# A change to a kernel

A Trainium2 kernel in raw Bass. Each change is traced through the code before it is run; then its result is given, and at the end why.

## The inputs

From the reference program:

~~~python
kernel_name = 'mk_conv_seq_d2_conv_nhwc256_r4_d6868b'
~~~

The reference program's inputs, by name, type and shape:

~~~text
x: float32 [1, 64, 64, 64]
L0_conv_sin_i: float32 [1, 64, 16]
L0_conv_cos_i: float32 [1, 64, 16]
L0_conv_sin_j: float32 [1, 64, 16]
L0_conv_cos_j: float32 [1, 64, 16]
L0_conv_gia: float32 [64]
L0_conv_bia: float32 [64]
L0_conv_gib: float32 [64]
L0_conv_bib: float32 [64]
L0_conv_Wq_i: float32 [64, 64]
L0_conv_Wkv_i: float32 [64, 128]
L0_conv_Wo_i: float32 [64, 64]
L0_conv_bo_i: float32 [64]
L0_conv_gja: float32 [64]
L0_conv_bja: float32 [64]
L0_conv_gjb: float32 [64]
L0_conv_bjb: float32 [64]
L0_conv_Wq_j: float32 [64, 64]
L0_conv_Wkv_j: float32 [64, 128]
L0_conv_Wo_j: float32 [64, 64]
L0_conv_bo_j: float32 [64]
L1_conv_ln1_w: float32 [64]
L1_conv_ln1_b: float32 [64]
L1_conv_in_proj_w: float32 [328, 64]
L1_conv_conv_w: float32 [192, 4]
L1_conv_conv_b: float32 [192]
L1_conv_dt_bias: float32 [8]
L1_conv_A_log: float32 [8]
L1_conv_D_param: float32 [8]
L1_conv_ssm_norm_w: float32 [128]
L1_conv_out_proj_w: float32 [64, 128]
L1_conv_ff_g: float32 [64]
L1_conv_ff_v: float32 [64, 64]
L1_conv_ff_b: float32 [64]
L1_conv_ln2_w: float32 [64]
L1_conv_ln2_b: float32 [64]
L1_conv_fc1_g: float32 [64]
L1_conv_fc1_v: float32 [64, 64]
L1_conv_fc1_b: float32 [64]
L1_conv_fc2_g: float32 [64]
L1_conv_fc2_v: float32 [64, 64]
L1_conv_fc2_b: float32 [64]
~~~

## The kernel

This version passes the check below. Parts that the changes do not touch are left out, as marked.

~~~python
from contextlib import ExitStack
import numpy as np
import concourse.bass as bass
from concourse import mybir
F32 = mybir.dt.float32
ALU = mybir.AluOpType
ACT = mybir.ActivationFunctionType
AX = mybir.AxisListType.X
P = 128
GRID = 64
DIM = 64
HEADS, HD = 4, 16
SSM_H, SSM_P, STATE = 8, 16, 32
INNER = SSM_H * SSM_P
LN_EPS = 1e-5
TILES = GRID // 2
CT = 8
CHUNKS = TILES // CT
CW = CT * GRID
ATT_CHUNKS = 2 * CHUNKS
PAIRS = ATT_CHUNKS * CT // 2
ATT_STEPS = PAIRS + 6
CONSTS = dict(ident=P, swap_sign=1, head_mask=HEADS, v_mask=P, tri=GRID, tri_quarter=GRID,
              later=P, ident2=GRID, mean_bd=P, sp_mask=2)
PARAMS = dict(wqkv_j=5 * DIM, wqkv_i=5 * DIM, cos_j=GRID, sin_j=GRID, cos_i=GRID,
# ... lines 26 to 28 left out
COLS = dict(ga_j=1, ba_j=1, gb_j=1, bb_j=1, ga_i=1, ba_i=1, gb_i=1, bb_i=1, bo_j=1, bo_i=1, ln1_w=1,
            ln1_b=1, ln2_w=1, ln2_b=1, ff_g=1, ff_b=1, fc1_g=1, fc1_b=1, fc2_g=1, fc2_b=1, conv_bbc=1)
def offsets(widths):
    at, out = 0, {}
    for name, w in widths.items():
        out[name] = (at, at + w)
        at += w
    return out, at
FOLD_STEP = 6
def attention_uses():
    steps = {-1: [(k, 0) for k in ("kA", "kB", "qA", "qB", "v", "vt0", "vt1")]}
    for n in range(PAIRS):
        g, slot = divmod(n, 4)
        uses = []
# ... lines 43 to 50 left out
        steps[n] = uses
    for n in range(PAIRS, ATT_STEPS):
        steps[n] = [("wo", ATT_CHUNKS - 1)] if n == PAIRS + 3 else []
    return steps
OUT_LAG = 12
SSM_STEPS = TILES - CT + OUT_LAG + 8
def ssm_uses():
    before = [use for q in range(CHUNKS + 2) for use in (("ut", q - 2), ("xt", q)) if 0 <= use[1] < CHUNKS]
    before += [("bc", 0), ("z0", 0), ("z1", 0)] + [("xp", n) for n in range(TILES // 2)]
    steps = {}
    for m in range(SSM_STEPS):
        uses = []
        if m % CT == 2 and m // CT + 1 < CHUNKS:
            uses.append(("bc", m // CT + 1))
        if m % CT == 3 and m // CT + 1 < CHUNKS:
            uses += [("z0", m // CT + 1), ("z1", m // CT + 1)]
        for lag, kinds in {0: ("ms", "op"), 2: ("yo",), 4: ("ht",), 5: ("f1",), 6: ("f2",), 7: ("fo",)}.items():
            c, rest = divmod(m - OUT_LAG - lag, CT)
            if rest == 0 and 0 <= c < CHUNKS:
                uses += [(k, c) for k in kinds]
        steps[m] = uses
    return before, steps
def build(nc, x, consts, params, cols, out):
    co, n_consts = offsets(CONSTS)
# ... lines 75 to 83 left out
    turned = nc.dram_tensor("attention_j_turned", (GRID, GRID, DIM), F32, kind="Internal").ap()
    turned_w = turned.rearrange("i (u t j) c -> t i u (j c)", t=2, j=2)
    turned_r = turned.rearrange("(u t i) j c -> t i j u c", t=2, i=2)
    with ExitStack() as ctx:
        def sb(name, shape, where=ctx):
            return where.enter_context(nc.sbuf_tensor(name, shape, F32))
        def sem(name):
            return ctx.enter_context(nc.semaphore(name))
        bank = [ctx.enter_context(nc.psum_tensor(f"bank{b}", [P, CW], F32)) for b in range(8)]
        RING, SCORE, PT, OZ = bank[0:2], bank[2:4], bank[4:6], bank[6:8]
        DEC, YT, GB = bank[2:4], bank[4:6], bank[6:8]
# ... lines 95 to 97 left out
        def cst(name):
            return c_sb[:, co[name][0]:co[name][1]]
        def par(name):
            return p_sb[:, po[name][0]:po[name][1]]
        def col(name, a=0, b=P):
            return l_sb[a:b, lo[name][0]:lo[name][1]]
        eps_col = sb("eps_col", [P, 3])
        x_tok = sb("x_tok", [P, 16, 2 * DIM])
        back = sb("back", [P, 16, 2 * DIM])
# ... lines 107 to 114 left out
        y_t = sb("y_t", [P, 2, CHUNKS, CW])
# ... lines 116 to 127 left out
        nrm_g = sb("nrm_g", [P, 3])
        a_neg = sb("a_neg", [P, SSM_H])
# ... lines 130 to 150 left out
        ssm = ExitStack()
        u2 = sb("u2", [P, CHUNKS, CW], ssm)
        ut_a = sb("ut_a", [P, TILES, 2, GRID], ssm)
        ut_b = sb("ut_b", [P, TILES, 2, GRID], ssm)
        xv = sb("xv", [P, TILES, INNER], ssm)
        xth = sb("xth", [P, 2, 4, INNER], ssm)
        dt_all = sb("dt_all", [P, 9, TILES * SSM_H], ssm)
        b_c = sb("b_c", [P, 2, CW], ssm)
        b_s = sb("b_s", [2 * STATE, 2, CW], ssm)
        c_s = sb("c_s", [2 * STATE, 2, CW], ssm)
        z_s = sb("z_s", [P, 2, 2, CT, GRID], ssm)
        a_msk = sb("a_msk", [P, 2, SSM_H, GRID], ssm)
        dec = sb("dec", [P, 2, SSM_H, GRID], ssm)
        mix = sb("mix", [P, 2, SSM_H, GRID], ssm)
        g_m = sb("g_m", [P, 2, 4, GRID], ssm)
        dtx = sb("dtx", [P, 2, 4, SSM_H, 2, SSM_P], ssm)
        d_x = sb("d_x", [P, 2, 4, SSM_H, 2, SSM_P], ssm)
        y_g = sb("y_g", [P, 2, 2, CT, GRID], ssm)
        ssm.close()
        y_sq = y_t[:, 0, 0:2, :].rearrange("p h (t j) -> p h t j", j=GRID)
        y_n, y_o = y_t[:, 0, 2, :], y_t[:, 0, 3, :]
        h_t, f_1, f_2, rms_l = (back[:, 4 * k:4 * k + 4, :].rearrange("p u n -> p (u n)") for k in range(4))
        rms_r, z_th = y_t[:, 1, 0, :], y_t[:, 1, 1:3, :]
        consts_in = sem("consts_in")
        params_in = sem("params_in")
        cols_in = sem("cols_in")
# ... lines 177 to 195 left out
        a_ready = sem("a_ready")
# ... lines 197 to 235 left out
        xv_ready = sem("xv_ready")
        dtv_ready = sem("dtv_ready")
        dt_chain = sem("dt_chain")
        dt_act = sem("dt_act")
        dt_ready = sem("dt_ready")
        xth_ready = sem("xth_ready")
        xs_ready = sem("xs_ready")
        x_scaled = sem("x_scaled")
# ... lines 244 to 255 left out
        y_summed = sem("y_summed")
        gated = sem("gated")
        y_squared = sem("y_squared")
        rms_logged = sem("rms_logged")
        rms_ready = sem("rms_ready")
        y_normed = sem("y_normed")
        yo_ready = sem("yo_ready")
        z1_ready = sem("z1_ready")
        h_ready = sem("h_ready")
        f1_ready = sem("f1_ready")
        f2_ready = sem("f2_ready")
# ... lines 267 to 270 left out
        block = ctx.enter_context(nc.Block())
        def filled(eng, use):
            r = ring_at[use]
            eng.wait_ge(ring_filled, r + 1)
            return RING[r % 2]
        def drained(eng, use):
            kind, g = use
            signal, count = {
                "v": (v_duped, g + 1), "kA": (rotated, 4 * g + 1), "kB": (rotated, 4 * g + 2),
                "qA": (rotated, 4 * g + 3), "qB": (rotated, 4 * g + 4), "vt0": (v_ready, 2 * g + 1),
                "vt1": (v_ready, 2 * g + 2), "wo": (wo_biased, g + 1), "yt": (y_turned, g + 1),
                "xt": (x1_ready, g + 1), "ut": (u2_ready, g + 1), "bc": (bc_biased, g + 1),
                "z0": (z_ready, 2 * g + 1), "z1": (z_ready, 2 * g + 2), "xp": (dtv_ready, g + 1),
                "ms": (rms_logged, g + 1), "op": (y_normed, g + 1), "yo": (z1_ready, g + 1),
                "ht": (h_ready, g + 1), "f1": (f1_ready, g + 1), "f2": (f2_ready, g + 1),
                "fo": (o_added, g + 1), "fold": (w_out_ready, 1)}[kind]
            eng.wait_ge(signal, count)
        def x_of(layer, q):
            return x_tok[:, 4 * q:4 * q + 4, :].rearrange("p u n -> p (u n)")
        def groups(ap):
            return ap.rearrange("p (a c) -> p a c", c=DIM)
        def xn_cols(d, c, sp):
            if d == 0:
                flat = xn_t[:, :, :, :].rearrange("p t s (k r) -> p (t s) k r", r=2)
                return flat[:, :, CT * c:CT * c + CT, sp].rearrange("p i k -> p k i")
            return xn_t[:, CT * c:CT * c + CT, sp, :]
        def wide(ap, n=CT):
            return ap.unsqueeze(1).broadcast_to([ap.shape[0], n, ap.shape[1]])
        def deep(ap, n):
            return ap.unsqueeze(2).broadcast_to([ap.shape[0], ap.shape[1], n])
        HALVES = [(tau, ip) for tau in range(2) for ip in range(2)]
        def part_of(tile, q, tau, ip):
            return tile[64 * tau:64 * tau + 64, 4 * q:4 * q + 4, DIM * ip:DIM * ip + DIM]
        @block.sync
        def _(sp):
            for q in range(CHUNKS):
                for tau, ip in HALVES:
                    sp.dma_start(part_of(x_tok, q, tau, ip), x_v[tau, ip, :, 4 * q:4 * q + 4]).then_inc(x_in[q], 16)
                if q == 1:
                    sp.dma_start(c_sb[:, :], consts).then_inc(consts_in, 16)
            sp.dma_start(l_sb[:, :], cols).then_inc(cols_in, 16)
            late = po["w_xbc"][0]
            sp.dma_start(p_sb[:, :late], params[:, :late]).then_inc(params_in, 16)
            sp.dma_start(p_sb[:, late:], params[:, late:]).then_inc(late_in, 16)
            for g in range(CHUNKS):
                sp.wait_ge(y_turned, g + 1)
                for tau in range(2):
                    sp.dma_start(turned_w[tau, :, 4 * g:4 * g + 4],
                                 y_tok[64 * tau:64 * tau + 64, g, :].rearrange("p (u n) -> p u n", u=4)).then_inc(turned_out, 16)
            sp.wait_ge(turned_out, 32 * CHUNKS)
            for q in range(CHUNKS):
                for tau, ip in HALVES:
                    sp.dma_start(part_of(back, q, tau, ip), turned_r[tau, ip, :, 4 * q:4 * q + 4]).then_inc(back_in[q], 16)
            sp.wait_ge(u_starts, 3)
            for q in range(CHUNKS):
                sp.wait_ge(u2_ready, q + 1)
                for dst, half, shift in ((ut_a, 0, 0), (ut_a, 1, 1), (ut_b, 0, 2), (ut_b, 1, 3)):
                    for m in range(2):
                        src = u2[64 * m:64 * m + 64, q, :].rearrange("p (t j) -> p t j", j=GRID)
                        sp.dma_start(dst[64 * half:64 * half + 64, CT * q:CT * q + CT, m, shift:GRID],
                                     src[:, :, 0:GRID - shift]).then_inc(ut_in[q], 16)
            for q in range(CHUNKS):
                sp.wait_ge(o_added, q + 1)
                for tau, ip in HALVES:
                    sp.dma_start(out_v[tau, ip, :, 4 * q:4 * q + 4], part_of(x_tok, q, tau, ip)).then_inc(out_done, 16)
            sp.wait_ge(out_done, 64 * CHUNKS)
        @block.tensor
        def _(pe):
            def mm(dst, lhsT, rhs, start=True, stop=True):
                return pe.matmul(dst, lhsT, rhs, start=start, stop=stop, skip_group_check=True)
            pe.wait_ge(consts_in, 16)
            def turn(dst, src, last_sem=None):
                for k in range(4):
                    last = pe.transpose(dst[:, P * k:P * k + P], src[:, P * k:P * k + P], cst("ident"))
                return last
# ... lines 346 to 353 left out
            def take(use):
                r = ring_at[use]
                if r >= 2:
                    drained(pe, order[r - 2])
                return RING[r % 2]
            Q, RQ, K, V, RK = (slice(DIM * k, DIM * k + DIM) for k in range(5))
# ... lines 360 to 436 left out
            def ssm_use(use):
# ... lines 438 to 462 left out
                        last = mm(dst[:, w * k:w * k + w], ut_a[:, t, :, :].rearrange("p s j -> p (s j)"), w_xdt[:, :],
                                  start=False, stop=True)
                elif kind == "ms":
                    pe.wait_ge(y_squared, c + 1)
                    for hh in range(2):
                        last = mm(dst[:, :], cst("mean_bd"), y_sq[:, hh, :, :].rearrange("p t j -> p (t j)"),
                                  start=hh == 0, stop=hh == 1)
                elif kind == "op":
                    for hh in range(2):
                        last = mm(dst[:, :], w_ofd[:, hh, :, :].rearrange("p s c -> p (s c)"),
                                  y_g[:, c % 2, hh, :, :].rearrange("p t j -> p (t j)"), start=hh == 0, stop=hh == 1)
                elif kind == "yo":
                    pe.wait_ge(yo_ready, c + 1)
                    last = turn(dst, y_o)
                elif kind == "ht":
                    pe.wait_ge(ln_done, 2 * CHUNKS + c + 1)
                    last = turn(dst, xhat[:, c % 2, :])
                elif kind == "f1":
                    pe.wait_ge(h_ready, c + 1)
                    last = mm(dst[:, :], par("fc1_vt"), h_t)
                elif kind == "f2":
                    pe.wait_ge(f1_ready, c + 1)
                    last = mm(dst[:, :], par("fc2_vt"), f_1)
                elif kind == "fo":
                    pe.wait_ge(f2_ready, c + 1)
                    last = turn(dst, f_2)
                last.then_inc(ring_filled, 1)
            for use in ssm_before:
                if use == ("bc", 0):
# ... lines 492 to 534 left out
        def wait_ln_turned(eng, m):
            if m < CHUNKS:
                eng.wait_ge(ln_turned, m + 1)
            else:
                filled(eng, ("ut" if m < 2 * CHUNKS else "ht", m % CHUNKS))
        def ln_vector_a(v, m):
            src = x_of(m // CHUNKS, m % CHUNKS)
            v.tensor_reduce(ln_s[:, m, :], groups(src), AX, ALU.add).then_inc(ln_sum, 1)
            v.wait_ge(ln_sum, m + 1)
            v.tensor_scalar(ln_n[:, m, :], ln_s[:, m, :], -1.0 / DIM, None, ALU.mult).then_inc(ln_negmean, 1)
            v.wait_ge(ln_negmean, m + 1)
            v.tensor_tensor(groups(cen[:, m % 2, :]), groups(src), deep(ln_n[:, m, :], DIM), ALU.add).then_inc(ln_centred, 1)
        def ln_scalar_a(a, m):
            a.wait_ge(ln_centred, m + 1)
            if m >= 2:
                a.wait_ge(ln_var, m - 1)
            a.activation(sqr[:, m % 2, :], cen[:, m % 2, :], ACT.Square).then_inc(ln_squared, 1)
        def ln_vector_b(v, m):
            v.wait_ge(ln_squared, m + 1)
            v.tensor_reduce(ln_v[:, m, :], groups(sqr[:, m % 2, :]), AX, ALU.add).then_inc(ln_var, 1)
        def ln_scalar_b(a, m):
            a.wait_ge(ln_var, m + 1)
            a.activation(ln_l[:, m, :], ln_v[:, m, :], ACT.Ln, bias=eps_col[:, 0:1], scale=1.0 / DIM).then_inc(ln_log, 1)
            a.wait_ge(ln_log, m + 1)
            a.activation(ln_r[:, m, :], ln_l[:, m, :], ACT.Exp, scale=-0.5).then_inc(ln_rstd, 1)
        def ln_vector_c(v, m):
            v.wait_ge(ln_rstd, m + 1)
            if m >= 2:
                wait_ln_turned(v, m - 2)
            v.tensor_tensor(groups(xhat[:, m % 2, :]), groups(cen[:, m % 2, :]), deep(ln_r[:, m, :], DIM), ALU.mult)\
                .then_inc(ln_done, 1)
        @block.vector
        def _(v):
# ... lines 568 to 597 left out
            def late_scales():
                v.wait_ge(nrm_rs, 1)
                for k, n in enumerate(("ff", "fc1", "fc2")):
                    v.tensor_tensor(nrm_g[:, k:k + 1], nrm_r[:, k:k + 1], col(f"{n}_g"), ALU.mult).then_inc(nrm_ready, 1)
                v.wait_ge(a_exped, 1)
                v.tensor_scalar(a_neg[:, :], a_exp[:, :], -1.0, None, ALU.mult).then_inc(a_ready, 1)
# ... lines 604 to 681 left out
            def z_use(use):
                hh, c = int(use[0][1]), use[1]
                src = filled(v, use)
                v.wait_ge(z_tanh, 2 * c + hh + 1)
                if c >= 2:
                    v.wait_ge(gated, 2 * (c - 2) + 2)
                v.scalar_tensor_tensor(z_s[:, c % 2, hh, :, :].rearrange("p t j -> p (t j)"), z_th[:, hh, :], 1.0, src[:, :],
                                       ALU.add, ALU.mult).then_inc(z_ready, 1)
            def bc_silu(c):
                v.wait_ge(bc_tanh, c + 1)
                if c >= 2:
                    v.wait_ge(g_scored, 2 * (c - 2) + 2)
                for dst, rows, ready in ((b_s, slice(0, 64), b_ready), (c_s, slice(64, 128), c_ready)):
                    v.scalar_tensor_tensor(dst[:, c % 2, :], b_c[rows, 1, :], 1.0, b_c[rows, 0, :], ALU.add, ALU.mult)\
                        .then_inc(ready, 1)
            def x_silu(k):
                v.wait_ge(xth_ready, k + 1)
                at = xv[:, 4 * k:4 * k + 4, :].rearrange("p t n -> p (t n)")
                v.scalar_tensor_tensor(at, xth[:, k % 2, :, :].rearrange("p t n -> p (t n)"), 1.0, at, ALU.add, ALU.mult)\
                    .then_inc(xs_ready, 1)
            z_use(("z0", 0))
            z_use(("z1", 0))
            bc_silu(0)
            for n in range(TILES // 2):
                src = filled(v, ("xp", n))[:, 0:2 * (INNER + SSM_H)].rearrange("p (t w) -> p t w", t=2)
                v.tensor_tensor(xv[:, 2 * n:2 * n + 2, :], src[:, :, 0:INNER], wide(par("conv_bx"), 2), ALU.add).then_inc(xv_ready, 1)
                v.tensor_tensor(dt_all[:, 0, 2 * SSM_H * n:2 * SSM_H * (n + 1)].rearrange("p (t h) -> p t h", t=2),
                                src[:, :, INNER:INNER + SSM_H], wide(par("dt_bias"), 2), ALU.add).then_inc(dtv_ready, 1)
                if n % 2 and n >= 3:
                    x_silu(n // 2 - 1)
            x_silu(TILES // 4 - 1)
            D = [dt_all[:, k, :] for k in range(9)]
            v.wait_ge(dtv_ready, TILES // 2)
            v.scalar_tensor_tensor(D[1], D[0], -1.0, D[0], ALU.mult, ALU.max).then_inc(dt_chain, 1)
            v.wait_ge(dt_act, 1)
            v.tensor_scalar(D[3], D[2], 1.0, None, ALU.add).then_inc(dt_chain, 1)
            v.wait_ge(dt_chain, 2)
            v.scalar_tensor_tensor(D[5], D[3], -1.0, D[2], ALU.add, ALU.subtract).then_inc(dt_chain, 1)
            v.reciprocal(D[6], D[3]).then_inc(dt_chain, 1)
            v.wait_ge(dt_chain, 4)
            v.tensor_tensor(D[7], D[5], D[6], ALU.mult).then_inc(dt_chain, 1)
            v.wait_ge(dt_chain, 5)
            v.wait_ge(dt_act, 2)
            v.tensor_tensor(D[8], D[4], D[7], ALU.subtract).then_inc(dt_chain, 1)
            v.wait_ge(dt_chain, 6)
            v.scalar_tensor_tensor(D[1], D[0], 0.0, D[8], ALU.max, ALU.add).then_inc(dt_chain, 1)
            v.wait_ge(dt_chain, 7)
            v.tensor_tensor(D[2].rearrange("p (t h) -> p t h", h=SSM_H), D[1].rearrange("p (t h) -> p t h", h=SSM_H),
                            wide(a_neg[:, :], TILES), ALU.mult).then_inc(dt_ready, 1)
            v.tensor_scalar(D[3], D[1], 0.5, None, ALU.mult).then_inc(dt_ready, 1)
            for m in range(SSM_STEPS):
                for use in ssm_steps[m]:
                    kind, c = use
                    if kind in ("z0", "z1"):
                        z_use(use)
                    elif kind == "op":
                        src = filled(v, use)
                        v.wait_ge(rms_ready, c + 1)
                        v.tensor_tensor(y_n, src[:, :], rms_r, ALU.mult).then_inc(y_normed, 1)
                        v.wait_ge(y_normed, c + 1)
                        v.tensor_scalar(y_o, y_n, nrm_g[:, 0:1], col("ff_b"), ALU.mult, ALU.add).then_inc(yo_ready, 1)
                    elif kind == "yo":
                        src = filled(v, use)
                        v.tensor_tensor(x_of(0, c), x_of(0, c), src[:, :], ALU.add).then_inc(z1_ready, 1)
                        v.wait_ge(z1_ready, c + 1)
                        ln_vector_a(v, 2 * CHUNKS + c)
                    elif kind == "f2":
                        src = filled(v, use)
                        v.tensor_scalar(f_2, src[:, :], nrm_g[:, 2:3], col("fc2_b"), ALU.mult, ALU.add).then_inc(f2_ready, 1)
                    elif kind == "fo":
                        src = filled(v, use)
                        v.tensor_tensor(x_of(0, c), x_of(0, c), src[:, :], ALU.add).then_inc(o_added, 1)
                if m % CT == 3 and m // CT + 1 < CHUNKS:
                    bc_silu(m // CT + 1)
                if m < TILES and m % 4 == 0:
                    k = m // 4
                    v.wait_ge(g_scored, k + 1)
                    if k >= 2:
                        v.wait_ge(mixed, 4 * (k - 2) + 4)
                    v.tensor_tensor(g_m[:, k % 2, :, :], GB[k % 2][:, 0:4 * GRID].rearrange("p (t j) -> p t j", j=GRID),
                                    wide(cst("tri_quarter"), 4), ALU.mult).then_inc(g_masked, 1)
                e = m - 1
                if 0 <= e < TILES:
# ... lines 765 to 772 left out
                if rest == 0 and 0 <= k < TILES // 4:
                    c = k // 2
                    v.wait_ge(y_summed, 4 * k + 4)
                    v.wait_ge(z_ready, 2 * c + 2)
                    if c >= 2:
                        filled(v, ("op", c - 2))
                    half = 4 * (k % 2)
                    v.tensor_tensor(y_g[:, c % 2, :, half:half + 4, :], YT[k % 2][:, :].rearrange("p (t h j) -> p h t j", t=4, h=2),
                                    z_s[:, c % 2, :, half:half + 4, :], ALU.mult).then_inc(gated, 1)
                c, rest = divmod(m - OUT_LAG - 3, CT)
                if rest == 0 and 0 <= c < CHUNKS:
                    ln_vector_b(v, 2 * CHUNKS + c)
                    ln_vector_c(v, 2 * CHUNKS + c)
        @block.scalar
        def _(a):
            a.preload_act_table_set("natural_log_exp_and_others")
            a.wait_ge(eps_set, 1)
            for q in range(CHUNKS + 2):
                if 1 <= q <= CHUNKS:
                    ln_scalar_b(a, q - 1)
                if q >= 2:
                    a.wait_ge(ln_turned, q - 1)
                    for m in range(2):
                        a.activation(xn_t[0:64, CT * (q - 2):CT * (q - 1), m, :],
                                     bank[2 + q][64 * m:64 * m + 64, :].rearrange("p (t j) -> p t j", j=GRID),
                                     ACT.Identity).then_inc(xn_ready, 1)
                if q < CHUNKS:
                    ln_scalar_a(a, q)
            a.wait_ge(cols_in, 16)
            def late_weights():
                a.wait_ge(late_in, 16)
                a.activation(a_exp[:, :], par("a_log"), ACT.Exp).then_inc(a_exped, 1)
                a.wait_ge(nrm_sum, 1)
                a.activation(nrm_l[:, :], nrm_s[:, :], ACT.Ln).then_inc(nrm_log, 1)
                a.wait_ge(nrm_log, 1)
                a.activation(nrm_r[:, :], nrm_l[:, :], ACT.Exp, scale=-0.5).then_inc(nrm_rs, 1)
# ... lines 809 to 827 left out
            def expand_k(g):
                a.wait_ge(k_added, g + 1)
                if g >= 2:
                    a.wait_ge(scored, 4 * (g - 2) + 4)
                for h in range(HEADS):
                    a.activation(k_bd[:, g % 2, h, :], k_rot[:, :], ACT.Identity, scale=cst("head_mask")[:, h:h + 1])\
                        .then_inc(k_ready, 1)
# ... lines 835 to 878 left out
            def bc_use(c):
                src = filled(a, ("bc", c))
                if c >= 1:
                    a.wait_ge(c_ready, c)
                a.activation(b_c[:, 0, :], src[:, :], ACT.Identity, bias=col("conv_bbc")).then_inc(bc_biased, 1)
                a.wait_ge(bc_biased, c + 1)
                a.activation(b_c[:, 1, :], b_c[:, 0, :], ACT.Tanh, scale=0.5).then_inc(bc_tanh, 1)
            def z_use(use):
                hh, c = int(use[0][1]), use[1]
                src = filled(a, use)
                if c >= 1:
                    a.wait_ge(z_ready, 2 * (c - 1) + hh + 1)
                a.activation(z_th[:, hh, :], src[:, :], ACT.Tanh, scale=0.5).then_inc(z_tanh, 1)
            bc_use(0)
            z_use(("z0", 0))
            z_use(("z1", 0))
            for k in range(TILES // 4):
                a.wait_ge(xv_ready, 2 * k + 2)
                if k >= 2:
                    a.wait_ge(xs_ready, k - 1)
                a.activation(xth[:, k % 2, :, :], xv[:, 4 * k:4 * k + 4, :], ACT.Tanh, scale=0.5).then_inc(xth_ready, 1)
            a.preload_act_table_set("natural_log_exp_and_others")
            a.wait_ge(dt_chain, 1)
            a.activation(dt_all[:, 2, :], dt_all[:, 1, :], ACT.Exp, scale=-1.0).then_inc(dt_act, 1)
            a.wait_ge(dt_chain, 2)
            a.activation(dt_all[:, 4, :], dt_all[:, 3, :], ACT.Ln).then_inc(dt_act, 1)
            for m in range(SSM_STEPS):
                for use in ssm_steps[m]:
                    kind, c = use
                    if kind == "bc":
                        bc_use(c)
                    elif kind in ("z0", "z1"):
                        z_use(use)
                    elif kind == "ms":
                        a.preload_act_table_set("natural_log_exp_and_others")
                        src = filled(a, use)
                        a.activation(rms_l, src[:, :], ACT.Ln, bias=eps_col[:, 1:2]).then_inc(rms_logged, 1)
                        a.wait_ge(rms_logged, c + 1)
                        if c >= 1:
                            a.wait_ge(y_normed, c)
                        a.activation(rms_r, rms_l, ACT.Exp, scale=-0.5).then_inc(rms_ready, 1)
                    elif kind == "ht":
                        src = filled(a, use)
                        a.activation(h_t, src[:, :], ACT.Identity, bias=col("ln2_b"), scale=col("ln2_w")).then_inc(h_ready, 1)
                    elif kind == "f1":
                        src = filled(a, use)
                        a.wait_ge(nrm_ready, 3)
                        a.activation(f_1, src[:, :], ACT.Gelu, bias=col("fc1_b"), scale=nrm_g[:, 1:2]).then_inc(f1_ready, 1)
                    elif kind == "yo":
                        ln_scalar_a(a, 2 * CHUNKS + c)
                if m < TILES:
                    a.wait_ge(decayed, m + 1)
                    if m >= 2:
                        a.wait_ge(mixed, m - 1)
                    a.activation(dec[:, m % 2, :, :].rearrange("p h t -> p (h t)"), DEC[m % 2][:, :], ACT.Exp).then_inc(dec_exped, 1)
                c, rest = divmod(m - OUT_LAG + 1, CT)
                if rest == 0 and 0 <= c < CHUNKS:
                    a.wait_ge(gated, 2 * c + 2)
                    if c >= 1:
                        filled(a, ("ms", c - 1))
                    a.activation(y_sq.rearrange("p h t j -> p (h t j)"),
                                 y_g[:, c % 2, :, :, :].rearrange("p h t j -> p (h t j)"), ACT.Square).then_inc(y_squared, 1)
                c, rest = divmod(m - OUT_LAG - 3, CT)
                if rest == 0 and 0 <= c < CHUNKS:
                    a.preload_act_table_set("natural_log_exp_and_others")
                    ln_scalar_b(a, 2 * CHUNKS + c)
        @block.gpsimd
        def _(gp):
            gp.memset(q_bd[:, :, :, :, :], 0.0).then_inc(q_zeroed, 1)
# ... lines 948 to 955 left out
            for d, n in enumerate("ji"):
                gp.tensor_scalar(w_att[d][:, 0:128], par(f"wqkv_{n}")[:, 0:128], col(f"ga_{n}"), None, ALU.mult).then_inc(w_scaled, 1)
                gp.tensor_scalar(w_att[d][:, 128:320], par(f"wqkv_{n}")[:, 128:320], col(f"gb_{n}"), None, ALU.mult)\
                    .then_inc(w_scaled, 1)
# ... lines 960 to 990 left out
            gp.wait_ge(ssm_zeroed, 2)
            gp.wait_ge(dt_ready, 2)
            gp.wait_ge(d_ready, 1)
            def scale_x(k, part):
                if part == 0:
                    gp.wait_ge(xs_ready, k + 1)
                    if k >= 2:
                        gp.wait_ge(y_summed, 4 * (k - 2) + 4)
                if k or part:
                    gp.wait_ge(x_scaled, 4 * k + part)
                s, which = part % 2, part // 2
                rows = slice(64 * s, 64 * s + 64)
                xs = xv[rows, 4 * k:4 * k + 4, :].rearrange("p t (h n) -> p t h n", h=SSM_H)
                if which == 0:
                    by = dt_all[rows, 3, 4 * SSM_H * k:4 * SSM_H * (k + 1)].rearrange("p (t h) -> p t h", t=4)\
                        .unsqueeze(3).broadcast_to([64, 4, SSM_H, SSM_P])
                else:
                    by = d_half[rows, :].unsqueeze(1).unsqueeze(3).broadcast_to([64, 4, SSM_H, SSM_P])
                gp.tensor_tensor((dtx, d_x)[which][rows, k % 2, :, :, s, :], xs, by, ALU.mult).then_inc(x_scaled, 1)
            for part in range(4):
                scale_x(0, part)
            for m in range(TILES):
                if m >= 2:
                    gp.wait_ge(decayed, m - 1)
                gp.wait_ge(x_scaled, min(max(m - 2, 0) + 4, TILES))
                gp.tensor_tensor(a_msk[:, m % 2, :, :], deep(dt_all[:, 2, SSM_H * m:SSM_H * (m + 1)], GRID), wide(cst("tri"), SSM_H),
                                 ALU.mult).then_inc(a_masked, 1)
                k, part = divmod(m + 2, 4)
                if 1 <= k < TILES // 4:
# ... lines 1020 to 1025 left out
    half, pos = row // 64, row % 64
    def put(name, value):
        c[:, co[name][0]:co[name][1]] = value
# ... lines 1029 to 1042 left out
def stack(*rows):
    a = np.concatenate(rows, axis=0)
    return np.concatenate([a, np.zeros((P - a.shape[0], a.shape[1]), a.dtype)], axis=0)
def two(w):
    z = np.zeros_like(w)
    return np.concatenate([np.concatenate([w, z], 1), np.concatenate([z, w], 1)], 0)
def pack(inp):
# ... lines 1050 to 1055 left out
    def put(name, value):
        p[:, po[name][0]:po[name][1]] = value
    def put_col(name, value):
        c[:value.shape[0], lo[name][0]] = value
    pair = np.arange(DIM) ^ 1
    for d in "ji":
# ... lines 1062 to 1066 left out
        for t in ("cos", "sin"):
            put(f"{t}_{d}", np.tile(l0(f"{t}_{d}")[0].T, (2 * HEADS, 1)))
        for k in ("ga", "ba", "gb", "bb"):
            put_col(f"{k}_{d}", l0(k[0] + d + k[1]))
        put_col(f"bo_{d}", np.tile(l0(f"bo_{d}"), 2))
# ... lines 1072 to 1088 left out
    for n in ("ff", "fc1", "fc2"):
        put(f"{n}_v", np.concatenate([l1(f"{n}_v")] * 2, 0))
        put_col(f"{n}_g", np.tile(l1(f"{n}_g"), 2))
        put_col(f"{n}_b", np.tile(l1(f"{n}_b"), 2))
# ... lines 1093 to 1096 left out
    for n in ("ln1_w", "ln1_b", "ln2_w", "ln2_b"):
        put_col(n, np.tile(l1(n), 2))
    bc = l1("conv_b")[INNER:]
    put_col("conv_bbc", np.concatenate([bc[:STATE], bc[:STATE], bc[STATE:], bc[STATE:]]))
    return p, c
def kernel(**inputs):
    import concourse.bacc as bacc
    from concourse.bass_utils import run_bass_kernel_spmd
    inp = {k: np.asarray(v) for k, v in inputs.items()}
    params, cols = pack(inp)
    arrays = {"x": np.ascontiguousarray(inp["x"]), "consts": constants(), "params": params, "cols": cols}
    nc = bacc.Bacc("TRN2", target_bir_lowering=False, num_devices=1)
    aps = {n: nc.dram_tensor(n, a.shape, mybir.dt.from_np(a.dtype), kind="ExternalInput").ap() for n, a in arrays.items()}
    out = nc.dram_tensor("out", (1, GRID, GRID, DIM), F32, kind="ExternalOutput").ap()
    build(nc, out=out, **aps)
    r = run_bass_kernel_spmd(nc, [arrays], core_ids=[0])
    return r.results[0]["out"]
~~~

## The check

Each version is built for the chip and then run in the instruction-level simulator with its race detector on. The run must end, and the outputs must be finite and agree with the reference within bounds. A version can fail by a data race, a semaphore race, a deadlock, NaN or inf, wrong values, a read of memory that it has not written, or a refusal by the build. The simulator fills memory that was never written with NaN and refuses most reads of bytes that still belong to an earlier tile. The race detector takes semaphore waits and drains, with what follows from them, as order. Queue order serves between TensorE's matmuls and transposes, except in the row-tile case below; on another engine it does not order a compute instruction's write after an earlier compute instruction's read, whatever the distance. It also counts as data races, when nothing orders them, two engines on one PSUM bank and 32-partition quadrant, reads included; two matmuls from different row tiles of one tiling mode into one bank and quadrant; and two Pool instructions in which different Q7 cores both read or both write the same 16 partitions, the cores being counted from each operand's start partition. A wait on an engine's compute instruction covers its earlier compute instructions. Most reads of SBUF or PSUM bytes last written under another tensor's name are refused, padding included.

## Change 1, to the kernel above

~~~diff
--- before.py
+++ after.py
@@ -52,23 +52,26 @@
     for n in range(PAIRS, ATT_STEPS):
         steps[n] = [("wo", ATT_CHUNKS - 1)] if n == PAIRS + 3 else []
     return steps
-OUT_LAG = 12
-SSM_STEPS = TILES - CT + OUT_LAG + 8
+PROJ_STEP = (21, 23, 29, 35)
+NORM_STEP = (24, 26, 32, 37)
+MLP_STEP = (27, 27, 39, 39)
+SQUARE_STEP = (19, 21, 28, 34)
+SSM_STEPS = 44
+DT_PARTS = ((0, TILES),)
 def ssm_uses():
     before = [use for q in range(CHUNKS + 2) for use in (("ut", q - 2), ("xt", q)) if 0 <= use[1] < CHUNKS]
-    before += [("bc", 0), ("z0", 0), ("z1", 0)] + [("xp", n) for n in range(TILES // 2)]
-    steps = {}
-    for m in range(SSM_STEPS):
-        uses = []
-        if m % CT == 2 and m // CT + 1 < CHUNKS:
-            uses.append(("bc", m // CT + 1))
-        if m % CT == 3 and m // CT + 1 < CHUNKS:
-            uses += [("z0", m // CT + 1), ("z1", m // CT + 1)]
-        for lag, kinds in {0: ("ms", "op"), 2: ("yo",), 4: ("ht",), 5: ("f1",), 6: ("f2",), 7: ("fo",)}.items():
-            c, rest = divmod(m - OUT_LAG - lag, CT)
-            if rest == 0 and 0 <= c < CHUNKS:
-                uses += [(k, c) for k in kinds]
-        steps[m] = uses
+    before += [("xp", n) for n in range(TILES // 2)] + [("bc", 0), ("z0", 0), ("z1", 0)]
+    steps = {m: [] for m in range(SSM_STEPS)}
+    for c in range(1, CHUNKS):
+        steps[CT * (c - 1) + 2].append(("bc", c))
+        steps[CT * (c - 1) + 3] += [("z0", c), ("z1", c)]
+    for c in range(CHUNKS):
+        steps[PROJ_STEP[c]] += [("ms", c), ("op", c)]
+        steps[PROJ_STEP[c] + 1].append(("yo", c))
+        steps[NORM_STEP[c]].append(("ht", c))
+        steps[MLP_STEP[c]].append(("f1", c))
+        steps[MLP_STEP[c] + 1 + c % 2].append(("f2", c))
+        steps[MLP_STEP[c] + 2 + c % 2].append(("fo", c))
     return before, steps
 def build(nc, x, consts, params, cols, out):
     co, n_consts = offsets(CONSTS)
@@ -153,8 +156,7 @@
         ut_a = sb("ut_a", [P, TILES, 2, GRID], ssm)
         ut_b = sb("ut_b", [P, TILES, 2, GRID], ssm)
         xv = sb("xv", [P, TILES, INNER], ssm)
-        xth = sb("xth", [P, 2, 4, INNER], ssm)
-        dt_all = sb("dt_all", [P, 9, TILES * SSM_H], ssm)
+        dt_fin = sb("dt_fin", [P, 2, TILES * SSM_H], ssm)
         b_c = sb("b_c", [P, 2, CW], ssm)
         b_s = sb("b_s", [2 * STATE, 2, CW], ssm)
         c_s = sb("c_s", [2 * STATE, 2, CW], ssm)
@@ -165,12 +167,15 @@
         g_m = sb("g_m", [P, 2, 4, GRID], ssm)
         dtx = sb("dtx", [P, 2, 4, SSM_H, 2, SSM_P], ssm)
         d_x = sb("d_x", [P, 2, 4, SSM_H, 2, SSM_P], ssm)
-        y_g = sb("y_g", [P, 2, 2, CT, GRID], ssm)
+        y_g = sb("y_g", [P, CHUNKS, 2, CT, GRID], ssm)
         ssm.close()
+        dt_tmp = y_t[:, 0, 0:3, :].rearrange("p a n -> p (a n)")[:, 0:5 * TILES * SSM_H].rearrange("p (k n) -> p k n", k=5)
+        xth = [ap.rearrange("p (t n) -> p t n", t=4) for ap in (y_t[:, 1, 0, :], y_t[:, 0, 3, :])]
         y_sq = y_t[:, 0, 0:2, :].rearrange("p h (t j) -> p h t j", j=GRID)
         y_n, y_o = y_t[:, 0, 2, :], y_t[:, 0, 3, :]
-        h_t, f_1, f_2, rms_l = (back[:, 4 * k:4 * k + 4, :].rearrange("p u n -> p (u n)") for k in range(4))
-        rms_r, z_th = y_t[:, 1, 0, :], y_t[:, 1, 1:3, :]
+        flat_back = [back[:, 4 * k:4 * k + 4, :].rearrange("p u n -> p (u n)") for k in range(4)]
+        h_t, f_1 = flat_back[0:2], flat_back[2:4]
+        rms_r, z_th, f_2, rms_l = y_t[:, 1, 0, :], y_t[:, 1, 1:3, :], y_t[:, 1, 1:3, :], y_t[:, 1, 3, :]
         consts_in = sem("consts_in")
         params_in = sem("params_in")
         cols_in = sem("cols_in")
@@ -256,6 +261,7 @@
         y_summed = sem("y_summed")
         gated = sem("gated")
         y_squared = sem("y_squared")
+        squares_added = sem("squares_added")
         rms_logged = sem("rms_logged")
         rms_ready = sem("rms_ready")
         y_normed = sem("y_normed")
@@ -463,14 +469,12 @@
                         last = mm(dst[:, w * k:w * k + w], ut_a[:, t, :, :].rearrange("p s j -> p (s j)"), w_xdt[:, :],
                                   start=False, stop=True)
                 elif kind == "ms":
-                    pe.wait_ge(y_squared, c + 1)
-                    for hh in range(2):
-                        last = mm(dst[:, :], cst("mean_bd"), y_sq[:, hh, :, :].rearrange("p t j -> p (t j)"),
-                                  start=hh == 0, stop=hh == 1)
+                    pe.wait_ge(squares_added, c + 1)
+                    last = mm(dst[:, :], cst("mean_bd"), y_sq[:, 0, :, :].rearrange("p t j -> p (t j)"))
                 elif kind == "op":
                     for hh in range(2):
                         last = mm(dst[:, :], w_ofd[:, hh, :, :].rearrange("p s c -> p (s c)"),
-                                  y_g[:, c % 2, hh, :, :].rearrange("p t j -> p (t j)"), start=hh == 0, stop=hh == 1)
+                                  y_g[:, c, hh, :, :].rearrange("p t j -> p (t j)"), start=hh == 0, stop=hh == 1)
                 elif kind == "yo":
                     pe.wait_ge(yo_ready, c + 1)
                     last = turn(dst, y_o)
@@ -479,13 +483,13 @@
                     last = turn(dst, xhat[:, c % 2, :])
                 elif kind == "f1":
                     pe.wait_ge(h_ready, c + 1)
-                    last = mm(dst[:, :], par("fc1_vt"), h_t)
+                    last = mm(dst[:, :], par("fc1_vt"), h_t[c % 2])
                 elif kind == "f2":
                     pe.wait_ge(f1_ready, c + 1)
-                    last = mm(dst[:, :], par("fc2_vt"), f_1)
+                    last = mm(dst[:, :], par("fc2_vt"), f_1[c % 2])
                 elif kind == "fo":
                     pe.wait_ge(f2_ready, c + 1)
-                    last = turn(dst, f_2)
+                    last = turn(dst, f_2[:, c % 2, :])
                 last.then_inc(ring_filled, 1)
             for use in ssm_before:
                 if use == ("bc", 0):
@@ -697,38 +701,43 @@
             def x_silu(k):
                 v.wait_ge(xth_ready, k + 1)
                 at = xv[:, 4 * k:4 * k + 4, :].rearrange("p t n -> p (t n)")
-                v.scalar_tensor_tensor(at, xth[:, k % 2, :, :].rearrange("p t n -> p (t n)"), 1.0, at, ALU.add, ALU.mult)\
+                v.scalar_tensor_tensor(at, xth[k % 2].rearrange("p t n -> p (t n)"), 1.0, at, ALU.add, ALU.mult)\
                     .then_inc(xs_ready, 1)
-            z_use(("z0", 0))
-            z_use(("z1", 0))
-            bc_silu(0)
+            def softplus(part):
+                first, end = DT_PARTS[part]
+                cols_of = slice(SSM_H * first, SSM_H * end)
+                T = [dt_tmp[:, k, cols_of] for k in range(5)]
+                F = [dt_fin[:, k, cols_of] for k in range(2)]
+                v.wait_ge(dtv_ready, end // 2)
+                v.scalar_tensor_tensor(T[1], T[0], -1.0, T[0], ALU.mult, ALU.max).then_inc(dt_chain, 1)
+                v.wait_ge(dt_act, 3 * part + 1)
+                v.tensor_scalar(F[1], F[0], 1.0, None, ALU.add).then_inc(dt_chain, 1)
+                v.wait_ge(dt_chain, 6 * part + 2)
+                v.scalar_tensor_tensor(T[3], F[1], -1.0, F[0], ALU.add, ALU.subtract).then_inc(dt_chain, 1)
+                v.wait_ge(dt_chain, 6 * part + 3)
+                v.wait_ge(dt_act, 3 * part + 3)
+                v.tensor_tensor(T[3], T[3], T[4], ALU.mult).then_inc(dt_chain, 1)
+                v.wait_ge(dt_chain, 6 * part + 4)
+                v.tensor_tensor(T[2], T[2], T[3], ALU.subtract).then_inc(dt_chain, 1)
+                v.wait_ge(dt_chain, 6 * part + 5)
+                v.scalar_tensor_tensor(T[1], T[0], 0.0, T[2], ALU.max, ALU.add).then_inc(dt_chain, 1)
+                v.wait_ge(dt_chain, 6 * part + 6)
+                v.wait_ge(a_ready, 1)
+                v.tensor_tensor(F[0].rearrange("p (t h) -> p t h", h=SSM_H), T[1].rearrange("p (t h) -> p t h", h=SSM_H),
+                                wide(a_neg[:, :], end - first), ALU.mult).then_inc(dt_ready, 1)
+                v.tensor_scalar(F[1], T[1], 0.5, None, ALU.mult).then_inc(dt_ready, 1)
             for n in range(TILES // 2):
                 src = filled(v, ("xp", n))[:, 0:2 * (INNER + SSM_H)].rearrange("p (t w) -> p t w", t=2)
                 v.tensor_tensor(xv[:, 2 * n:2 * n + 2, :], src[:, :, 0:INNER], wide(par("conv_bx"), 2), ALU.add).then_inc(xv_ready, 1)
-                v.tensor_tensor(dt_all[:, 0, 2 * SSM_H * n:2 * SSM_H * (n + 1)].rearrange("p (t h) -> p t h", t=2),
+                v.tensor_tensor(dt_tmp[:, 0, 2 * SSM_H * n:2 * SSM_H * (n + 1)].rearrange("p (t h) -> p t h", t=2),
                                 src[:, :, INNER:INNER + SSM_H], wide(par("dt_bias"), 2), ALU.add).then_inc(dtv_ready, 1)
-                if n % 2 and n >= 3:
-                    x_silu(n // 2 - 1)
-            x_silu(TILES // 4 - 1)
-            D = [dt_all[:, k, :] for k in range(9)]
-            v.wait_ge(dtv_ready, TILES // 2)
-            v.scalar_tensor_tensor(D[1], D[0], -1.0, D[0], ALU.mult, ALU.max).then_inc(dt_chain, 1)
-            v.wait_ge(dt_act, 1)
-            v.tensor_scalar(D[3], D[2], 1.0, None, ALU.add).then_inc(dt_chain, 1)
-            v.wait_ge(dt_chain, 2)
-            v.scalar_tensor_tensor(D[5], D[3], -1.0, D[2], ALU.add, ALU.subtract).then_inc(dt_chain, 1)
-            v.reciprocal(D[6], D[3]).then_inc(dt_chain, 1)
-            v.wait_ge(dt_chain, 4)
-            v.tensor_tensor(D[7], D[5], D[6], ALU.mult).then_inc(dt_chain, 1)
-            v.wait_ge(dt_chain, 5)
-            v.wait_ge(dt_act, 2)
-            v.tensor_tensor(D[8], D[4], D[7], ALU.subtract).then_inc(dt_chain, 1)
-            v.wait_ge(dt_chain, 6)
-            v.scalar_tensor_tensor(D[1], D[0], 0.0, D[8], ALU.max, ALU.add).then_inc(dt_chain, 1)
-            v.wait_ge(dt_chain, 7)
-            v.tensor_tensor(D[2].rearrange("p (t h) -> p t h", h=SSM_H), D[1].rearrange("p (t h) -> p t h", h=SSM_H),
-                            wide(a_neg[:, :], TILES), ALU.mult).then_inc(dt_ready, 1)
-            v.tensor_scalar(D[3], D[1], 0.5, None, ALU.mult).then_inc(dt_ready, 1)
+            for part in range(len(DT_PARTS)):
+                softplus(part)
+            x_silu(0)
+            bc_silu(0)
+            z_use(("z0", 0))
+            z_use(("z1", 0))
+            x_silu(1)
             for m in range(SSM_STEPS):
                 for use in ssm_steps[m]:
                     kind, c = use
@@ -747,12 +756,14 @@
                         ln_vector_a(v, 2 * CHUNKS + c)
                     elif kind == "f2":
                         src = filled(v, use)
-                        v.tensor_scalar(f_2, src[:, :], nrm_g[:, 2:3], col("fc2_b"), ALU.mult, ALU.add).then_inc(f2_ready, 1)
+                        v.tensor_scalar(f_2[:, c % 2, :], src[:, :], nrm_g[:, 2:3], col("fc2_b"), ALU.mult, ALU.add).then_inc(f2_ready, 1)
                     elif kind == "fo":
                         src = filled(v, use)
                         v.tensor_tensor(x_of(0, c), x_of(0, c), src[:, :], ALU.add).then_inc(o_added, 1)
                 if m % CT == 3 and m // CT + 1 < CHUNKS:
                     bc_silu(m // CT + 1)
+                if m % 4 == 1 and m // 4 + 2 < TILES // 4:
+                    x_silu(m // 4 + 2)
                 if m < TILES and m % 4 == 0:
                     k = m // 4
                     v.wait_ge(g_scored, k + 1)
@@ -774,15 +785,13 @@
                     c = k // 2
                     v.wait_ge(y_summed, 4 * k + 4)
                     v.wait_ge(z_ready, 2 * c + 2)
-                    if c >= 2:
-                        filled(v, ("op", c - 2))
                     half = 4 * (k % 2)
-                    v.tensor_tensor(y_g[:, c % 2, :, half:half + 4, :], YT[k % 2][:, :].rearrange("p (t h j) -> p h t j", t=4, h=2),
+                    v.tensor_tensor(y_g[:, c, :, half:half + 4, :], YT[k % 2][:, :].rearrange("p (t h j) -> p h t j", t=4, h=2),
                                     z_s[:, c % 2, :, half:half + 4, :], ALU.mult).then_inc(gated, 1)
-                c, rest = divmod(m - OUT_LAG - 3, CT)
-                if rest == 0 and 0 <= c < CHUNKS:
-                    ln_vector_b(v, 2 * CHUNKS + c)
-                    ln_vector_c(v, 2 * CHUNKS + c)
+                for c in range(CHUNKS):
+                    if m == NORM_STEP[c] - 1:
+                        ln_vector_b(v, 2 * CHUNKS + c)
+                        ln_vector_c(v, 2 * CHUNKS + c)
         @block.scalar
         def _(a):
             a.preload_act_table_set("natural_log_exp_and_others")
@@ -889,19 +898,25 @@
                 if c >= 1:
                     a.wait_ge(z_ready, 2 * (c - 1) + hh + 1)
                 a.activation(z_th[:, hh, :], src[:, :], ACT.Tanh, scale=0.5).then_inc(z_tanh, 1)
+            def x_tanh(k):
+                a.wait_ge(xv_ready, 2 * k + 2)
+                if k >= 2:
+                    a.wait_ge(xs_ready, k - 1)
+                a.activation(xth[k % 2], xv[:, 4 * k:4 * k + 4, :], ACT.Tanh, scale=0.5).then_inc(xth_ready, 1)
+            for part, (first, end) in enumerate(DT_PARTS):
+                w, u, v_abs, ln_u, inv_u = (t[:, SSM_H * first:SSM_H * end] for t in (
+                    dt_fin[:, 0, :], dt_fin[:, 1, :], dt_tmp[:, 1, :], dt_tmp[:, 2, :], dt_tmp[:, 4, :]))
+                a.wait_ge(dt_chain, 6 * part + 1)
+                a.activation(w, v_abs, ACT.Exp, scale=-1.0).then_inc(dt_act, 1)
+                a.wait_ge(dt_chain, 6 * part + 2)
+                a.activation(ln_u, u, ACT.Ln).then_inc(dt_act, 1)
+                a.wait_ge(dt_act, 3 * part + 2)
+                a.activation(inv_u, ln_u, ACT.Exp, scale=-1.0).then_inc(dt_act, 1)
+            x_tanh(0)
             bc_use(0)
             z_use(("z0", 0))
             z_use(("z1", 0))
-            for k in range(TILES // 4):
-                a.wait_ge(xv_ready, 2 * k + 2)
-                if k >= 2:
-                    a.wait_ge(xs_ready, k - 1)
-                a.activation(xth[:, k % 2, :, :], xv[:, 4 * k:4 * k + 4, :], ACT.Tanh, scale=0.5).then_inc(xth_ready, 1)
-            a.preload_act_table_set("natural_log_exp_and_others")
-            a.wait_ge(dt_chain, 1)
-            a.activation(dt_all[:, 2, :], dt_all[:, 1, :], ACT.Exp, scale=-1.0).then_inc(dt_act, 1)
-            a.wait_ge(dt_chain, 2)
-            a.activation(dt_all[:, 4, :], dt_all[:, 3, :], ACT.Ln).then_inc(dt_act, 1)
+            x_tanh(1)
             for m in range(SSM_STEPS):
                 for use in ssm_steps[m]:
                     kind, c = use
@@ -910,8 +925,11 @@
                     elif kind in ("z0", "z1"):
                         z_use(use)
                     elif kind == "ms":
-                        a.preload_act_table_set("natural_log_exp_and_others")
+                        if c == 0:
+                            a.preload_act_table_set("natural_log_exp_and_others")
                         src = filled(a, use)
+                        if c >= 1:
+                            a.wait_ge(rms_ready, c)
                         a.activation(rms_l, src[:, :], ACT.Ln, bias=eps_col[:, 1:2]).then_inc(rms_logged, 1)
                         a.wait_ge(rms_logged, c + 1)
                         if c >= 1:
@@ -919,11 +937,13 @@
                         a.activation(rms_r, rms_l, ACT.Exp, scale=-0.5).then_inc(rms_ready, 1)
                     elif kind == "ht":
                         src = filled(a, use)
-                        a.activation(h_t, src[:, :], ACT.Identity, bias=col("ln2_b"), scale=col("ln2_w")).then_inc(h_ready, 1)
+                        a.activation(h_t[c % 2], src[:, :], ACT.Identity, bias=col("ln2_b"), scale=col("ln2_w")).then_inc(h_ready, 1)
                     elif kind == "f1":
                         src = filled(a, use)
                         a.wait_ge(nrm_ready, 3)
-                        a.activation(f_1, src[:, :], ACT.Gelu, bias=col("fc1_b"), scale=nrm_g[:, 1:2]).then_inc(f1_ready, 1)
+                        a.activation(f_1[c % 2], src[:, :], ACT.Gelu, bias=col("fc1_b"), scale=nrm_g[:, 1:2]).then_inc(f1_ready, 1)
+                        if c == 1:
+                            a.preload_act_table_set("natural_log_exp_and_others")
                     elif kind == "yo":
                         ln_scalar_a(a, 2 * CHUNKS + c)
                 if m < TILES:
@@ -931,17 +951,17 @@
                     if m >= 2:
                         a.wait_ge(mixed, m - 1)
                     a.activation(dec[:, m % 2, :, :].rearrange("p h t -> p (h t)"), DEC[m % 2][:, :], ACT.Exp).then_inc(dec_exped, 1)
-                c, rest = divmod(m - OUT_LAG + 1, CT)
-                if rest == 0 and 0 <= c < CHUNKS:
-                    a.wait_ge(gated, 2 * c + 2)
-                    if c >= 1:
-                        filled(a, ("ms", c - 1))
-                    a.activation(y_sq.rearrange("p h t j -> p (h t j)"),
-                                 y_g[:, c % 2, :, :, :].rearrange("p h t j -> p (h t j)"), ACT.Square).then_inc(y_squared, 1)
-                c, rest = divmod(m - OUT_LAG - 3, CT)
-                if rest == 0 and 0 <= c < CHUNKS:
-                    a.preload_act_table_set("natural_log_exp_and_others")
-                    ln_scalar_b(a, 2 * CHUNKS + c)
+                if m % 4 == 0 and m // 4 + 2 < TILES // 4:
+                    x_tanh(m // 4 + 2)
+                for c in range(CHUNKS):
+                    if m == SQUARE_STEP[c]:
+                        a.wait_ge(gated, 2 * c + 2)
+                        if c >= 1:
+                            filled(a, ("ms", c - 1))
+                        a.activation(y_sq.rearrange("p h t j -> p (h t j)"),
+                                     y_g[:, c, :, :, :].rearrange("p h t j -> p (h t j)"), ACT.Square).then_inc(y_squared, 1)
+                    if m == NORM_STEP[c] - 1:
+                        ln_scalar_b(a, 2 * CHUNKS + c)
         @block.gpsimd
         def _(gp):
             gp.memset(q_bd[:, :, :, :, :], 0.0).then_inc(q_zeroed, 1)
@@ -1002,18 +1022,25 @@
                 rows = slice(64 * s, 64 * s + 64)
                 xs = xv[rows, 4 * k:4 * k + 4, :].rearrange("p t (h n) -> p t h n", h=SSM_H)
                 if which == 0:
-                    by = dt_all[rows, 3, 4 * SSM_H * k:4 * SSM_H * (k + 1)].rearrange("p (t h) -> p t h", t=4)\
+                    by = dt_fin[rows, 1, 4 * SSM_H * k:4 * SSM_H * (k + 1)].rearrange("p (t h) -> p t h", t=4)\
                         .unsqueeze(3).broadcast_to([64, 4, SSM_H, SSM_P])
                 else:
                     by = d_half[rows, :].unsqueeze(1).unsqueeze(3).broadcast_to([64, 4, SSM_H, SSM_P])
                 gp.tensor_tensor((dtx, d_x)[which][rows, k % 2, :, :, s, :], xs, by, ALU.mult).then_inc(x_scaled, 1)
             for part in range(4):
                 scale_x(0, part)
-            for m in range(TILES):
+            for m in range(SSM_STEPS):
+                scaled = min(max(m - 2, 0) + 4, TILES)
+                if m - 1 in SQUARE_STEP:
+                    gp.wait_ge(x_scaled, scaled)
+                    gp.wait_ge(y_squared, SQUARE_STEP.index(m - 1) + 1)
+                    gp.tensor_tensor(y_sq[:, 0, :, :], y_sq[:, 0, :, :], y_sq[:, 1, :, :], ALU.add).then_inc(squares_added, 1)
+                if m >= TILES:
+                    continue
                 if m >= 2:
                     gp.wait_ge(decayed, m - 1)
-                gp.wait_ge(x_scaled, min(max(m - 2, 0) + 4, TILES))
-                gp.tensor_tensor(a_msk[:, m % 2, :, :], deep(dt_all[:, 2, SSM_H * m:SSM_H * (m + 1)], GRID), wide(cst("tri"), SSM_H),
+                gp.wait_ge(x_scaled, scaled)
+                gp.tensor_tensor(a_msk[:, m % 2, :, :], deep(dt_fin[:, 0, SSM_H * m:SSM_H * (m + 1)], GRID), wide(cst("tri"), SSM_H),
                                  ALU.mult).then_inc(a_masked, 1)
                 k, part = divmod(m + 2, 4)
                 if 1 <= k < TILES // 4:
~~~

### Trace

1. Hunks in order.
- Step tables PROJ/NORM/MLP/SQUARE_STEP; `xp` moves ahead of `bc`/`z0`/`z1` in `before`.
- `xth` and `dt_all` go; `dt_fin` arrives; `y_g` grows to CHUNKS slots.
- Views: `dt_tmp` on `y_t[:, 0, 0:3]`; `xth` on `y_t[:, 1, 0]` and `y_t[:, 0, 3]`; `h_t`, `f_1` doubled in `back`; `f_2` on `y_t[:, 1, 1:3]`; `rms_l` on `y_t[:, 1, 3]`.
- New semaphore `squares_added`; PE `ms` becomes one matmul; `op` reads `y_g[:, c]`; `f1`/`f2`/`fo` read alternating slots.
- Vector: `softplus`, new prologue order, `x_silu(m // 4 + 2)` inside the loop, gate without its `filled` wait, norm by table.
- Scalar: three dt activations, `x_tanh`, fewer table preloads, squares by table.
- Pool: `dt_fin` operands, squares addition, loop extended to 44.

2. Space. `y_g` goes from 8192 to 16384 bytes per partition. `xth` gives back 4096, and `dt_all` to `dt_fin` goes from 9216 to 2048. The net is 3072 bytes less. `dt_tmp` uses 1280 of 1536 elements.

3. Reordered `before`. PE has `if use == ("bc", 0):` with its body left out, and the `xp` body is partly left out too. Whether `xp` relied on a wait in that branch cannot be told from the printed lines.

4. `softplus`: does any step read early? There is one part, end 32.
- V waits `dtv_ready` 16 and writes T1 (chain 1). Scalar waits chain 1 and writes F0 (act 1).
- V waits act 1 and writes F1 (chain 2). Scalar waits chain 2, writes T2 (act 2), waits act 2, writes T4 (act 3).
- V waits chain 2 and writes T3 (chain 3), waits chain 3 and act 3 for the product (chain 4), waits 4 for T2 (chain 5), waits 5 for T1 (chain 6), then waits 6 and `a_ready`.
- F1 is rewritten last; its readers, the Ln (act 2) and T3 (chain 3), have been waited for. Every increment has its wait.

5. `dt_tmp` against earlier `y_t` readers and later users. T0 is written after `filled(v, ("xp", 0))`, a PE increment that follows all `ut`/`xt` uses, so earlier PE reads are covered. `y_sq` overwrites T0..T3 only after Scalar waits `gated` 2, a V increment later than the dt chain. `y_n` covers T4, whose V reader is chain 4, already waited. Ordered.

6. `f_2` over `z_th`: can `f2` c=0 at step 28 overwrite tanh data still needed? The last z uses are at step 19. PE refills their ring slots only after `z_ready` 7 and 8, by `drained`, and V's `filled(v, ("f2", 0))` follows that. Closed by `drained`.

7. Slot `xth[0]` against `rms_r`, both `y_t[:, 1, 0, :]`. Even k ends at 6: `x_tanh(6)` at Scalar m=16, `x_silu(6)` at V m=17. `rms_r` is first written at Scalar m=21. At m=20 Scalar waits `mixed` 19; the visible `e = m - 1` puts that mixing at V m=19 if it runs on V, though the incrementing line is left out. On that reading the V read at m=17 is covered.

8. Slot `xth[1]` against `y_o`, both `y_t[:, 0, 3, :]`. When is the last odd k used?
- Scalar: `if m % 4 == 0 and m // 4 + 2 < TILES // 4`, so k=3 at m=4, 5 at m=12, 7 at m=20.
- V: `if m % 4 == 1 and m // 4 + 2 < TILES // 4`, so k=3 at m=5, 5 at m=13, 7 at m=21.
- `PROJ_STEP[0]` is 21, so `steps[21]` holds `("ms", 0), ("op", 0)`.

In V's loop the uses run before `x_silu`. At m=21 V first handles `op`: it waits for the ring and `rms_ready` 1, writes `y_n`, waits `y_normed` 1, and writes `y_o` with `.then_inc(yo_ready, 1)`. Next comes `x_silu(7)`, whose only wait is `xth_ready` 8, and it reads `xth[7 % 2]`, the same 512 columns.

9. Could the tanh land after `y_o` and save the value? `rms_ready` 1 is incremented by Scalar at its m=21, after `x_tanh(7)` at its m=20, so the tanh write precedes `y_o` on every schedule. `xth_ready` 8 is therefore already satisfied and holds nothing between the two V instructions. No other use at step 21 and no `bc_silu` (21 % 8 = 5) stands between them.

10. Does V's queue order the `y_o` write before the `x_silu(7)` read? The Trainium skill's Vector engine page says the pipeline drain does not make a same-engine read-after-write safe without a semaphore, and measures stale tails. V never waits on `yo_ready` here. In the adjacent pair, `y_n` to `y_o`, a wait on `y_normed` stands exactly for this. So the write of `y_t[:, 0, 3, :]` and the read by `x_silu(7)` are unordered. Even in program order, tiles 28 to 31 would get `(y_o + 1) * x` in place of `(tanh + 1) * x`.

11. Remaining places.
- Squares: Pool waits `y_squared`, adds in place, and PE waits `squares_added`; Scalar's next square waits `filled(a, ("ms", c - 1))`. Ordered.
- Pool at m=20 needs `y_squared` 1 from Scalar m=19, which needs `decayed` 20 from masks already issued; no cycle.
- `y_g[:, c]` is written once per chunk, so the removed `filled` wait on `op` protects nothing now.
- `rms_l` is rewritten after `rms_ready` c. The double `h_t` and `f_1` are at least as loose as one slot, and their ring fills advance through `h_ready` and `f1_ready`.
- The gate's lag is left out, so the c=3 square at 34 and `op` at 35 cannot be fully counted.

12. Weighing. The collision at step 21 is met on every schedule from printed lines: unordered accesses to one SBUF range, with wrong values as its further consequence. The `bc` branch and gate lag stay unseen. The race detector should report the unordered pair before any output comparison.

Verdict before the run: it fails with a data race (chance of passing: 4 in 100).

### Result

The version failed with a data race.

~~~text
RaceCondition: Single-core race (core 0)
READ(y_t) without proper synchronization with prior op WRITE(y_t) which is DVE instruction #318, but this READ is only synchronized with DVE instructions through #317.
Prior Instruction I-2983 : DVE TensorScalarPtr wait:S[y_normed]>=1 out=[dt.float32@y_t_set+1536:[[4096, 128], [1, 512]]] in=[dt.float32@y_t_set+1024:[[4096, 128], [1, 512]], dt.float32@nrm_g_set:[[3, 128], [1, 1]], dt.float32@l_sb_set+15:[[21, 128], [1, 1]]] op0=AluOpType.mult reverse0=False op1=AluOpType.add reverse1=False apply_transpose=False is_tensor_scalar_addr=False is_scalar_tensor_tensor=False is_tensor_tensor_scan=False negate_second_output=False  update:S[yo_ready]++1
Current Instruction I-2985 : DVE TensorScalarPtr wait:S[xth_ready]>=8 out=[dt.float32@xv_set+3584:[[4096, 128], [1, 512]]] in=[dt.float32@y_t_set+1536:[[4096, 128], [1, 512]], 1, dt.float32@xv_set+3584:[[4096, 128], [1, 512]]] op0=AluOpType.add reverse0=False op1=AluOpType.mult reverse1=False apply_transpose=False is_tensor_scalar_addr=False is_scalar_tensor_tensor=True is_tensor_tensor_scan=False negate_second_output=False  update:S[xs_ready]++1
~~~

## Trying a fix

Step 10 found it: instruction #318, I-2983, writes `y_o` at y_t+1536 for chunk 0; I-2985 is `x_silu(7)`, reading the same 512 columns as `xth[1]` behind only `xth_ready` 8. Ordering alone would keep wrong data, so the patch gives the odd tanh slots their own storage.

~~~diff
--- before.py
+++ after.py
@@ -169,7 +169,8 @@
         d_x = sb("d_x", [P, 2, 4, SSM_H, 2, SSM_P], ssm)
         y_g = sb("y_g", [P, CHUNKS, 2, CT, GRID], ssm)
+        xth_odd = sb("xth_odd", [P, CW], ssm)
         ssm.close()
         dt_tmp = y_t[:, 0, 0:3, :].rearrange("p a n -> p (a n)")[:, 0:5 * TILES * SSM_H].rearrange("p (k n) -> p k n", k=5)
-        xth = [ap.rearrange("p (t n) -> p t n", t=4) for ap in (y_t[:, 1, 0, :], y_t[:, 0, 3, :])]
+        xth = [ap.rearrange("p (t n) -> p t n", t=4) for ap in (y_t[:, 1, 0, :], xth_odd[:, :])]
         y_sq = y_t[:, 0, 0:2, :].rearrange("p h (t j) -> p h t j", j=GRID)
         y_n, y_o = y_t[:, 0, 2, :], y_t[:, 0, 3, :]
~~~

`y_o` and odd tanh slots no longer share bytes, and no step moves. The new tensor takes 2048 bytes of the 3072 saved, and stands last so that other addresses stay. Slot 0 should be free before `rms_r`, as step 7 argues. The main risks are an earlier tensor's readers under the new bytes and a fault in steps after 21, where the gate lag and part of the mixing are left out. Chance of passing: 76 in 100.

The patched version passed the check.

The patched version passed in the simulator (it was not run on a chip), so the forecast's two risks did not appear there. The patch cures the fault: `xth_odd` separates the odd tanh slots from `y_o`, with no added wait and no moved step. It gives up half of the `xth` reuse of `y_t`, for 2048 bytes per partition. The allocations of earlier tensors were left out, and that placement was a guess.

## Why change 1 failed

The deciding rule is the one given under The check: outside TensorE, a compute instruction's read after an earlier compute write of the same engine needs a semaphore wait or an explicit drain, or what follows from them; the Trainium skill's Vector engine page warns of the same read after write without a semaphore. A chip would be harmed by the failing version: the tanh, finished before `rms_ready` 1, is overwritten by an instruction issued ahead of its reader, with no wait between the two. Before the change `xth` was its own buffer, and every `x_silu` ran before the loop.

The trace in hindsight. The forecast before the run was right, and steps 8 to 10 decided it. Step 3 (the `bc` branch), step 7 (where `mixed` is incremented) and the gate lag in step 11 rested on left-out lines. The pass of the patched version, which leaves all of those lines and the loop's timing alone, settles them for the simulator; the even slot still shares bytes with `rms_r`, so step 7's case was run as traced. No second fault showed.

To carry over. When a scratch buffer becomes a view of a buffer with later users, find the loop step of its last read and of the new owner's first write, and within one step follow the order in which the engine's code issues them. Then find what orders that read before that write: between compute instructions outside TensorE, the order of issue alone does not count.
